# A change to a kernel

A Trainium2 kernel in raw Bass. Each change is traced through the code before it is run; then its result is given, and at the end why.

## The inputs

From the reference program:

~~~python
kernel_name = 'mk_perceiver_d2_seqx_r4_9c1bb4'
~~~

The reference program's inputs, by name, type and shape:

~~~text
x: float32 [1, 256, 512]
ctx_2048: float32 [1, 4096, 512]
mask_BxS2_bk0: bool [1, 4096]
L0_attn_wq: float32 [512, 512]
L0_attn_wk: float32 [512, 512]
L0_attn_wv: float32 [512, 512]
L0_attn_wo: float32 [512, 512]
L0_ffn_gate_w: float32 [32, 512]
L0_ffn_w11: float32 [32, 256, 512]
L0_ffn_w33: float32 [32, 256, 512]
L0_ffn_w22: float32 [32, 512, 256]
L0_ffn_sw1: float32 [512, 512]
L0_ffn_sw2: float32 [512, 512]
L0_ffn_sw3: float32 [512, 512]
L1_attn_Wq: float32 [2048, 512]
L1_attn_bq: float32 [2048]
L1_attn_Wk: float32 [512, 512]
L1_attn_bk: float32 [512]
L1_attn_Wv: float32 [512, 512]
L1_attn_bv: float32 [512]
L1_attn_Wo: float32 [512, 2048]
L1_attn_bo: float32 [512]
L1_attn_key_weights: float32 [32]
L1_ffn_gate_w: float32 [512, 8]
L1_ffn_w_gate: float32 [8, 512, 352]
L1_ffn_w_up: float32 [8, 512, 352]
L1_ffn_w_down: float32 [8, 352, 512]
L1_ffn_sw_gate: float32 [512, 704]
L1_ffn_sw_up: float32 [512, 704]
L1_ffn_sw_down: float32 [704, 512]
~~~

## The kernel

This version passes the check below. Parts that the changes do not touch are left out, as marked.

~~~python
from contextlib import ExitStack
import concourse.bass as bass
from concourse import mybir
F32 = mybir.dt.float32
BF16 = mybir.dt.bfloat16
F32R = mybir.dt.float32r
ALU = mybir.AluOpType
ACT = mybir.ActivationFunctionType
AX = mybir.AxisListType
P = 128
T = 256
TA = T // P
D = 512
DC = D // P
S2 = 4096
EPS = 1e-5
HIGHEST = 3.4e38
SR = 6
WU = 2 * DC * P + D
XH = 16
XC = T // XH
XS = S2 * D // T
XT = XS // P
XHA = P // XC
XSCALE = 0.25
KR = 3 * XC + 2
# ... lines 27 to 41 stand in the diff
FIRST_BUSY = 18
class Count:
    def __init__(self, sem):
        self.sem, self.n = sem, 0
    def inc(self, ins, by=1):
        ins.then_inc(self.sem, by)
        self.n += by
        return self.n
def size(dt):
    return 2 if dt == BF16 else 1 if dt == mybir.dt.uint8 else 4
class Area:
    def __init__(self, nc, lo, hi):
        self.nc, self.base, self.hi = nc, lo, hi
    def at(self, kib, name, shape, dt=F32):
        n = size(dt)
        for d in shape[1:]:
            n *= d
        assert self.base + kib * 1024 + n <= self.hi, (name, kib, n)
        self.end = kib + n / 1024
        return self.nc.alloc_sbuf_tensor_at(name, shape, dt, offset=self.base + int(kib * 1024))
class Shared:
    pass
class Gates:
    pass
def setup(nc, ctx):
    g = Shared()
    g.nc = nc
    def sb(name, shape, dt=F32):
        return ctx.enter_context(nc.sbuf_tensor(name, shape, dt))
    def sem(name):
        return ctx.enter_context(nc.semaphore(name))
    g.sem = sem
    g.bank = ctx.enter_context(nc.psum_tensor("bank", [P, 8, 512], F32))
    g.ident = sb("ident", [P, P])
    g.identb = sb("identb", [P, P], BF16)
    g.X = sb("X", [P, TA, D])
    g.xn = sb("xn", [P, TA, D])
    g.xnT = sb("xnT", [P, DC, T])
    g.stats = sb("stats", [P, TA, 6])
    g.mv = sb("mv", [P, TA, 2])
    g.rstd = sb("rstd", [P, TA, 1])
    g.var = sb("var", [P, TA, 1])
    g.std = sb("std", [P, TA, 1])
    g.small = sb("head_sums", [P, 8, 2])
    g.rden = sb("head_rden", [P, 4, 2])
    g.warm = sb("warm", [P, 1])
    g.arena_size = 184 * 1024
    slab = ctx.enter_context(nc.sbuf_tensor("slab", [P, g.arena_size // 4], F32))
    g.slab = slab
    base = nc.sbuf_base - g.arena_size
    g.area = Area(nc, base, base + g.arena_size)
    g.ident_ready = sem("ident_ready")
    g.dve_step = Count(sem("dve_step"))
    g.var_ready = sem("var_ready")
    g.std_ready = sem("std_ready")
    g.xn_ready = sem("xn_ready")
    g.xn_turned = sem("xn_turned")
    g.xnT_ready = sem("xnT_ready")
    g.stage = 0
    return g
def norm_dve(g, dve, k, link):
    nc = g.nc
    for a in range(TA):
        ins = nc.vector.bn_stats(g.stats[:, a, :], g.X[:, a, :])
    link(ins)
    for a in range(TA):
        ins = nc.vector.bn_aggr(g.mv[:, a, :], g.stats[:, a, :])
    link(ins)
    nc.vector.tensor_scalar(g.var[:, :, :], g.mv[:, :, 1:2], EPS, None, ALU.add).then_inc(g.var_ready, 1)
    dve.wait_ge(g.std_ready, k + 1)
    link(nc.vector.reciprocal(g.rstd[:, :, :], g.std[:, :, :]))
    if k == 0:
        for a in range(TA):
            ins = nc.vector.tensor_scalar(g.std[:, a, :], g.rstd[:, a, :], g.rstd[:, a, :], None, ALU.mult)
        link(ins)
        for a in range(TA):
            ins = nc.vector.tensor_scalar(g.std[:, a, :], g.std[:, a, :], -0.5, g.var[:, a, :], ALU.mult, ALU.mult)
        link(ins)
        for a in range(TA):
            ins = nc.vector.tensor_scalar(g.rstd[:, a, :], g.std[:, a, :], 1.5, g.rstd[:, a, :], ALU.add, ALU.mult)
        link(ins)
    else:
        link(nc.vector.tensor_tensor(g.std[:, :, :], g.rstd[:, :, :], g.rstd[:, :, :], ALU.mult))
        link(nc.vector.scalar_tensor_tensor(out=g.std[:, :, :], in0=g.std[:, :, :], scalar=-0.5, in1=g.var[:, :, :],
                                            op0=ALU.mult, op1=ALU.mult))
        link(nc.vector.scalar_tensor_tensor(out=g.rstd[:, :, :], in0=g.std[:, :, :], scalar=1.5, in1=g.rstd[:, :, :],
                                            op0=ALU.add, op1=ALU.mult))
    for a in range(TA):
        nc.vector.tensor_scalar(g.xn[:, a, :], g.X[:, a, :], g.mv[:, a, 0:1], g.rstd[:, a, :],
                                ALU.subtract, ALU.mult).then_inc(g.xn_ready, 1)
def norm_act(g, act, k):
    act.wait_ge(g.ident_ready, 2)
    g.nc.scalar.activation(g.warm[:, :], g.ident[:, 0:1], ACT.Sqrt)
    act.wait_ge(g.var_ready, k + 1)
    g.nc.scalar.activation(g.std[:, :, :], g.var[:, :, :], ACT.Sqrt).then_inc(g.std_ready, 1)
def norm_turn_act(g, act, k):
    for a in range(TA):
        act.wait_ge(g.xn_turned, TA * (k - 1) + a + 1)
        g.nc.scalar.copy(g.xnT[:, :, a * P:a * P + P],
                         g.bank[:, 6 + a, :].rearrange("p (d t) -> p d t", d=DC)).then_inc(g.xnT_ready, 1)
def keep_busy(g, times, b):
    wide = g.identb[:, :].unsqueeze(1).to_broadcast([P, 4, P])
    for i in range(times):
        g.nc.tensor.matmul(g.bank[:, b, :], g.identb[:, :], wide, start=True, stop=True)
def norm_turn_pe(g, pe, k):
    keep_busy(g, 8, 5)
    for a in range(TA):
        pe.wait_ge(g.xn_ready, TA * k + a + 1)
        for d in range(DC):
            ins = g.nc.tensor.transpose(g.bank[:, 6 + a, d * P:d * P + P], g.xn[:, a, d * P:d * P + P], g.ident[:, :])
        ins.then_inc(g.xn_turned, 1)
    keep_busy(g, 5, 5)
def cross_attention_0(g, x, ctx_rows, ctx_vt, first_loads):
    nc, sem, bank, ident, X, xn = g.nc, g.sem, g.bank, g.ident, g.X, g.xn
    dve_step = g.dve_step
    at = g.area.at
    kst = at(32, "kst", [P, 2, XK], F32R)
    qst = at(64, "qst", [P, XH, D], F32R)
    probs = at(96, "probs", [P, PR, 512])
    vraw = at(120, "vraw", [P, 2, XT, XC])
    vext = at(128, "vext", [P, 2, XT, 2 * XC])
    kraw = at(144, "kraw", [P, 2, 1024])
    ksplit = at(152, "ksplit", [P, 2, 1024], F32R)
    qsplit = at(160, "qsplit", [P, 2, TA, D], F32R)
    nd = [at(32, "nd0", [P, 4, 2, D]), at(144, "nd1", [P, 4, 2, D])]
    osb = at(168, "osb", [P, 2, D])
    pm = at(172, "pm", [P, 2, 4, 8])
    negmax = at(172.25, "negmax", [P, 2, 4])
# ... lines 170 to 177 stand in the diff
    kraw_loaded = [sem("kraw_loaded0"), sem("kraw_loaded1")]
    vraw_loaded = [sem("vraw_loaded0"), sem("vraw_loaded1")]
    split_step = sem("split_step")
    split_stored = sem("split_stored")
    first_high_stored = sem("first_high_stored")
    stack_lo = [sem("stack_lo0"), sem("stack_lo1")]
    stack_hi = [sem("stack_hi0"), sem("stack_hi1")]
    const_set = sem("const_set")
    v_ready = sem("v_ready")
    qsplit_ready = sem("qsplit_ready")
    pre_scores = sem("pre_scores")
    pre_reduced = sem("pre_reduced")
    negmax_ready = sem("negmax_ready")
    nsplit_step = sem("nsplit_step")
    negmax_turned = sem("negmax_turned")
    negmax_stacked = sem("negmax_stacked")
    scores = sem("scores")
    probs_ready = sem("probs_ready")
    pv_done = sem("pv_done")
    o_copied = sem("o_copied")
    o_stored = [sem("o_stored0"), sem("o_stored1")]
    nd_loaded = [sem("nd_loaded0"), sem("nd_loaded1")]
# ... lines 200 to 211 stand in the diff
        @block.sync
        def _(sp):
            def load_raw(h):
                sp.dma_start(kraw[:, h % 2, :], ctx_rows[h]).then_inc(kraw_loaded[h % 2], 16)
            def load_v(h):
                sp.dma_start(vraw[:, h % 2], ctx_vt[h]).then_inc(vraw_loaded[h % 2], 16)
            def load_nd(h):
                r = XC * (h % XHA)
                sp.dma_start(nd[h // XHA][r:r + XC].rearrange("c g k t -> c (g k) t"),
                             oscratch[h].rearrange("(q c) t -> c q t", c=XC)).then_inc(nd_loaded[h // XHA], 16)
            def store_split(h):
                sp.wait_ge(split_step, 2 * h + 2)
                sp.dma_start(kscratch[h].rearrange("k p n -> p k n"), ksplit[:, :, :].bitcast(F32)).then_inc(split_stored, 16)
            def load_rows(h, half, rows):
                row, part = rows
                keys = kscratch[h, part].rearrange("(c s) n -> c (s n)", c=XC)
                for j in range(2):
                    lo = half * XK // 2
                    sp.dma_start(kst[64 * j + row:64 * j + row + XC, h % 2, lo:lo + XK // 2].bitcast(F32),
                                 keys[:, j * XK + lo:j * XK + lo + XK // 2]).then_inc([stack_lo, stack_hi][half][h % 2], 16)
            def load_stack(h, half):
                if half == 0:
                    sp.wait_ge(split_stored, 16 * h + 16)
                if h >= 2:
                    sp.wait_ge(scores, XT * (h - 2) + XT // 2 * (half + 1))
                for rows in K_ROWS:
                    load_rows(h, half, rows)
            def load_q(h):
                for row, part in Q_ROWS:
# ... lines 241 to 248 stand in the diff
            sp.wait_ge(split_step, 2)
            sp.dma_start(kscratch[0, 1], ksplit[:, 1, :].bitcast(F32)).then_inc(split_stored, 16)
            sp.wait_ge(first_high_stored, 16)
            load_rows(0, 0, K_ROWS[0])
            load_rows(0, 0, K_ROWS[2])
            sp.wait_ge(split_stored, 16)
            load_rows(0, 0, K_ROWS[1])
            sp.wait_ge(stack_lo[0], 192)
            load_stack(0, 1)
            sp.wait_ge(qsplit_ready, 4)
            for h in range(XH):
                if h < XH - 1:
# ... lines 261 to 275 stand in the diff
                if h < XH - 2:
                    sp.wait_ge(split_step, 2 * h + 2)
                    load_raw(h + 2)
                    sp.wait_ge(v_ready, h + 1)
                    load_v(h + 2)
                if 3 <= h < 7:
                    first_loads(sp, h - 3)
            sp.wait_ge(o_stored[0], 16 * XH // 2)
            sp.wait_ge(nd_set, 2)
            load_nd(XH - 2)
            sp.wait_ge(scores, XT * (XH - 1))
            for h in range(XHA):
                load_nd(h)
        @block.gpsimd
        def _(pool):
            for j in range(2):
                nc.gpsimd.memset(qst[64 * j + 32:64 * j + 34, 0, :].bitcast(F32), 0.0).then_inc(const_set, 1)
            pool.wait_ge(const_set, 2)
            nc.gpsimd.memset(ident[:, :], 0.0).then_inc(g.ident_ready, 1)
            pool.wait_ge(g.ident_ready, 1)
            nc.gpsimd.affine_select(out=ident[:, :], in_=ident[:, :], compare_op=ALU.not_equal, fill=1.0, base=0,
                                    pattern=[[-1, P]], channel_multiplier=1).then_inc(g.ident_ready, 1)
            pool.wait_ge(g.ident_ready, 2)
            for j in range(2):
                nc.gpsimd.memset(kst[64 * j + 32:64 * j + 34, 0, 0:XK // 2].bitcast(F32), 1.0).then_inc(const_set, 1)
            pool.wait_ge(const_set, 4)
            def split(h):
                pool.wait_ge(kraw_loaded[h % 2], h // 2 * 16 + 16)
                if h > 0:
                    pool.wait_ge(split_stored, 16 * h)
                    if h == 1:
                        pool.wait_ge(first_high_stored, 16)
                    nc.gpsimd.tensor_copy(ksplit[:, 0, :], kraw[:, h % 2, :]).then_inc(split_step, 1)
                pool.wait_ge(split_step, 2 * h + 1)
                nc.gpsimd.tensor_tensor(ksplit[:, 1, :], kraw[:, h % 2, :], ksplit[:, 0, :].bitcast(F32),
                                        ALU.subtract).then_inc(split_step, 1)
            def values(h):
                pool.wait_ge(vraw_loaded[h % 2], h // 2 * 16 + 16)
                if h >= 2:
                    pool.wait_ge(pv_done, XG * (h - 1))
                nc.gpsimd.tensor_copy(vext[:, h % 2, :, 0:XC], vraw[:, h % 2]).then_inc(v_ready, 1)
            split(0)
            pool.wait_ge(qsplit_ready, 4)
            pool.wait_ge(split_step, 2)
            for j in range(2):
                nc.gpsimd.memset(kst[64 * j + 32:64 * j + 34, 0, XK // 2:XK].bitcast(F32), 1.0).then_inc(const_set, 1)
            pool.wait_ge(const_set, 6)
            split(1)
            pool.wait_ge(split_step, 4)
            for j in range(2):
                nc.gpsimd.memset(kst[64 * j + 32:64 * j + 34, 1, :].bitcast(F32), 1.0).then_inc(const_set, 1)
# ... lines 327 to 336 stand in the diff
            values(0)
# ... lines 338 to 349 stand in the diff
                if h < XH - 2:
                    split(h + 2)
        @block.vector
        def _(dve):
            def link(ins):
                dve.wait_ge(dve_step.sem, dve_step.inc(ins))
            dve.wait_ge(x_loaded, 16)
            norm_dve(g, dve, 0, link)
            for a in range(TA):
                dve.wait_ge(g.xn_ready, a + 1)
# ... lines 360 to 378 stand in the diff
            rows = ident[:, :].rearrange("p (e c) -> p c e", e=4)
            nc.vector.memset(select[:, 0, 0:XC], 0.0)
            nc.vector.tensor_reduce(select[:, 0, XC:], rows[:, 0:XC, :], AX.X, ALU.add)
            for n in range(2):
                ins = nc.vector.tensor_reduce(select[:, 1, n * XC:n * XC + XC], rows[:, XC:, :], AX.X, ALU.add)
            ins.then_inc(nd_set, 1)
            for a in (1, 0):
                dve.wait_ge(nd_loaded[a], 16 * (XHA - a))
                for q in range(1, 4):
                    link(nc.vector.tensor_tensor(nd[a][:, 0], nd[a][:, 0], nd[a][:, q], ALU.add))
                link(nc.vector.reciprocal(nd[a][:, 1, 1, :], nd[a][:, 0, 1, :]))
                link(nc.vector.tensor_tensor(nd[a][:, 0, 0, :], nd[a][:, 0, 0, :], nd[a][:, 1, 1, :], ALU.mult))
                link(nc.vector.tensor_tensor(X[:, a, :], X[:, a, :], nd[a][:, 0, 0, :], ALU.add))
            dve.wait_ge(last_summed, 1)
            link(nc.vector.reciprocal(last_rden[96:P, :], bank[96:P, 0, :]))
            dve.wait_ge(last_summed, 2)
            link(nc.vector.tensor_tensor(last_num[96:P, :], bank[96:P, 1, :], last_rden[96:P, :], ALU.mult))
            nc.vector.tensor_tensor(X[96:P, 1, :], X[96:P, 1, :], last_num[96:P, :], ALU.add).then_inc(x_final, 1)
            dve.wait_ge(x_final, 1)
        @block.scalar
        def _(act):
            def copy_o(h):
                act.wait_ge(pv_done, XG * (h + 1))
# ... lines 402 to 410 stand in the diff
            nc.scalar.copy(ksplit[:, 0, :], kraw[:, 0, :]).then_inc(split_step, 1)
            act.wait_ge(g.var_ready, 1)
            nc.scalar.activation(g.std[:, :, :], g.var[:, :, :], ACT.Sqrt).then_inc(g.std_ready, 1)
            for row, part in Q_ROWS:
                act.wait_ge(qsplit_ready, part + 1)
# ... lines 416 to 426 stand in the diff
                    nc.scalar.activation(probs[:, (XT * h + n) % PR, :], bank[:, bank_of(h, n), :], ACT.Exp,
                                         scale=XSCALE).then_inc(probs_ready, 1)
                    if n == 4 and h > 0:
                        copy_o(h - 1)
# ... lines 431 to 444 stand in the diff
                    if r == 0:
                        pe.wait_ge(stack_lo[h % 2], 192 * (h // 2 + 1))
                        pe.wait_ge(const_set, 4 if h == 0 else 10)
                    if r == 16:
                        pe.wait_ge(stack_hi[h % 2], 96 * (h // 2 + 1))
                        pe.wait_ge(const_set, 6)
                    if h > 0 or r >= 2:
                        pe.wait_ge(pre_reduced, XP * h + r - 1)
                ins = nc.tensor.matmul(bank[:, 2 * (r % 2) + j, :], qst[64 * j:64 * j + KR, h, tt * P:tt * P + P],
                                       kst[64 * j:64 * j + KR, h % 2, c * 512:c * 512 + 512], start=True, stop=True)
# ... lines 455 to 470 stand in the diff
                cols = slice(D // 2 * half, D // 2 * half + D // 2)
                if half == 0:
                    pe.wait_ge(probs_ready, XT * h + 4 * q + 4)
                    if q == 0:
                        pe.wait_ge(v_ready, h + 1)
                        if h > 0:
                            pe.wait_ge(o_copied, h)
                for e in range(4):
                    n = 4 * q + e
                    ins = nc.tensor.matmul(bank[32 * e:32 * e + 32, 6, cols], vext[:, h % 2, chunk(n), :], probs[:, (XT * h + n) % PR, cols],
                                           start=q == 0 and half == 0, stop=q == XG - 1 and half == 1)
                if half == 1:
                    ins.then_inc(pv_done, 1)
            def pv_group(h, q):
                pe.wait_ge(probs_ready, XT * h + 4 * q + 4)
                if q == 0:
                    pe.wait_ge(v_ready, h + 1)
                    pe.wait_ge(o_copied, h)
                for e in range(4):
                    n = 4 * q + e
                    ins = nc.tensor.matmul(bank[32 * e:32 * e + 32, 6, :], vext[:, h % 2, chunk(n), :], probs[:, (XT * h + n) % PR, :],
                                           start=q == 0, stop=q == XG - 1)
                ins.then_inc(pv_done, 1)
            def late_score(h, n):
                s = n - 2 * LAGP
                if s >= 0:
                    score(h, s)
                elif h > 0:
                    score(h - 1, XT + s)
            def late_values(h, i):
                q, half = divmod(i - LAGP - 1 - PVLAG, 2)
                if q >= 0:
                    pv(h, q, half)
                elif h > 0:
                    pv(h - 1, XG + q, half)
            def keep_busy(times):
                for i in range(times):
                    for j in range(2):
                        nc.tensor.matmul(bank[:, 2 + j, :], qst[64 * j:64 * j + KR, XH - 2, 0:P],
                                         kst[64 * j:64 * j + KR, (XH - 1) % 2, 0:512], start=True, stop=True)
# ... lines 511 to 517 stand in the diff
                    pre(0, r, j)
# ... lines 519 to 543 stand in the diff
                    keep_busy(1)
                late_values(last, i)
            for q in range(XG + VLAG):
                if q < XG:
                    for e in range(4):
                        score(last, 4 * q + e)
                    keep_busy(2 - q % 2)
                if q == 0:
                    late_values(last, LAGP)
                elif q == 1:
                    late_values(last, LAGP + 1)
                    late_values(last, LAGP + 2)
                if q >= VLAG:
                    pv_group(last, q - VLAG)
            pe.wait_ge(nd_set, 3)
            pe.wait_ge(o_copied, XH)
            for n in (1, 0):
                nc.tensor.matmul(bank[96:P, 1 - n, :], select[:, n, :], osb[:, 1, :], start=True, stop=True).then_inc(last_summed, 1)
def self_attention(g, k, name, heads, dk, q_tiles, kv_tile_of, v_col_of, pairs, w, wo_high, wo_rest, table, kw, bias, area_at,
                   turned_sb, late, job_banks, turn_banks, fills, wo_slot, wo_early, w_loaded, tables_loaded, wo_loaded, first_loads, later_loads, ahead):
    nc, sem, bank, X = g.nc, g.sem, g.bank, g.X
    per = P // dk
    NQ = q_tiles * P
    NP = heads // 2
    jobs = [("k", 0, a) for a in range(TA)] + [("v", 0, a) for a in range(TA)]
    jobs += [("q", c, a) for c in range(NQ // 512) for a in range(TA)]
    J = len(jobs)
    EARLY = J - late
    at = lambda kib, what, shape: area_at(kib, f"{name}_{what}", shape)
    qtok = at(0, "qtok", [P, TA, NQ])
    kib = TA * NQ * 4 / 1024
    ktok = at(kib, "ktok", [P, TA, 512])
    vtok = at(kib + 4, "vtok", [P, TA, 512])
    rot = at(kib + 8, "rot", [P, 3, 2, 512])
    qT = at(kib + 20, "qT", [P, q_tiles, T])
    kT = at(2 * kib + 20, "kT", [P, 4, T])
    soft = at(2 * kib + 24, "soft", [P, SR, 3 * P])
    aohi = area_at(0, f"{name}_aohi", [P, q_tiles, T], F32R)
    aolo = area_at(kib + 20, f"{name}_aolo", [P, q_tiles, T], F32R)
    nmax = g.small[:, 0:4]
    denom = g.small[:, 4:8]
    rden = g.rden
    proj_done = sem(name + "_proj_done")
    rot_step = Count(sem(name + "_rot_step"))
    rotated = sem(name + "_rotated")
    v_copied = sem(name + "_v_copied")
    turned = sem(name + "_turned")
    turn_copied = sem(name + "_turn_copied")
    s_ready = sem(name + "_s_ready")
    maxed = sem(name + "_maxed")
    exp_done = sem(name + "_exp_done")
    inverted = sem(name + "_inverted")
    normed = sem(name + "_normed")
    p_turned = sem(name + "_p_turned")
    pt_copied = sem(name + "_pt_copied")
    pv_done = sem(name + "_pv_done")
    ao_hi = sem(name + "_ao_hi")
    ao_lo = sem(name + "_ao_lo")
    wo_hi = sem(name + "_wo_hi")
    wo_lo = sem(name + "_wo_lo")
    out_done = sem(name + "_out_done")
    rot_jobs = [j for j, (kind, c, a) in enumerate(jobs) if kind != "v"]
    v_jobs = [j for j, (kind, c, a) in enumerate(jobs) if kind == "v"]
    RJ = len(rot_jobs)
    RE = RJ - late - (1 if late else 0)
    TE = RE - (1 if late else 0)
    first_ahead, pieces = ahead[4:]
    def ends_tile(m):
        return 0 <= m < NP and (2 * m + 2) % per == 0
    def wo_tile_at(i):
        return i * q_tiles // NP if i < NP and i * q_tiles % NP == 0 else None
    with nc.Block() as block:
        @block.sync
        def _(sp):
            first_loads(sp)
            if later_loads:
                sp.wait_ge(proj_done, J)
                later_loads(sp)
        @block.tensor
        def _(pe):
# ... lines 624 to 642 left out
            def turn(r):
                kind, c, a = jobs[rot_jobs[r]]
                pe.wait_ge(rotated, r + 1)
                if r >= 2:
                    pe.wait_ge(turn_copied, r - 1)
                src = (ktok if kind == "k" else qtok)[:, a, 512 * c:512 * c + 512]
                for f in range(4):
                    ins = nc.tensor.transpose(bank[:, turn_banks[r], f * P:f * P + P], src[:, f * P:f * P + P], g.ident[:, :])
                ins.then_inc(turned, 1)
# ... lines 652 to 664 left out
            def turn_probs(n, fill):
# ... lines 666 to 669 left out
                for f in range(3):
                    ins = nc.tensor.transpose(bank[:, 2 + n % 2, f * P:f * P + P], soft[:, n % SR, f * P:f * P + P], g.ident[:, :])
# ... lines 672 to 700 left out
            for j in range(EARLY):
                may_project(j)
                project(j, range(DC))
                while r < RJ and rot_jobs[r] <= j - 2:
                    turn(r)
                    r += 1
            if not late:
                for r in range(r, RJ):
                    turn(r)
                    keep_busy(g, 6, 7)
            pe.wait_ge(v_copied, TA)
            for i in range(NP + 5):
                if late and 0 <= i - 1 < RJ - TE:
                    turn(TE + i - 1)
# ... lines 715 to 719 left out
                elif i < 3:
# ... lines 721 to 732 left out
        def _(dve):
            def link(ins):
                dve.wait_ge(g.dve_step.sem, g.dve_step.inc(ins))
            norm_dve(g, dve, k, link)
            def rotate(r):
# ... lines 738 to 746 left out
                cos = tab[:, a, 0, :].unsqueeze(1).to_broadcast([P, 512 // dk, dk])
# ... lines 748 to 754 left out
                for t in range(2):
                    s1 = sin[:, :, t].unsqueeze(1).to_broadcast([P, 512 // dk, dk // 2])
# ... lines 757 to 759 left out
                if kind == "q" and kw is not None:
                    n = rot_step.inc(nc.vector.tensor_tensor(rot[:, 0, r % 2, :], rot[:, 0, r % 2, :], rot[:, 1, r % 2, :], ALU.add))
                    dve.wait_ge(rot_step.sem, n)
                    f = kw[:, 512 // dk * c:512 // dk * (c + 1)].unsqueeze(2).to_broadcast([P, 512 // dk, dk])
# ... lines 764 to 827 left out
            if bias is not None:
                for a in range(TA):
                    link(nc.vector.tensor_tensor(X[:, a, :], X[:, a, :], bias["o"], ALU.add))
            for a in range(TA):
                dve.wait_ge(out_done, a + 1)
                link(nc.vector.tensor_tensor(X[:, a, :], X[:, a, :], bank[:, 6 + a, :], ALU.add))
        @block.scalar
        def _(act):
            norm_act(g, act, k)
            norm_turn_act(g, act, k)
            def copy_turn(r):
# ... lines 839 to 841 left out
                nc.scalar.copy(dst[:, 4 * c:4 * c + 4, a * P:a * P + P],
# ... lines 843 to 850 left out
            def copy_turned(n):
# ... lines 852 to 854 left out
                nc.scalar.copy(turned_sb[n % 4][:, :], bank[:, 2 + n % 2, 0:3 * P]).then_inc(pt_copied, 1)
            def high_ao(m):
                q = 2 * m // per
                act.wait_ge(pv_done, 2 * m + 2)
                nc.scalar.copy(aohi[:, q, :], bank[:, 4 + q % 2, 0:T]).then_inc(ao_hi, 1)
            def high_ahead(piece):
# ... lines 861 to 864 left out
                ins = nc.scalar.copy(rings.hi[k][j][:, cols], raw[k][:, j, cols])
                if half == 1:
                    ins.then_inc(rings.w_hi, 1)
            def high_wo(q):
# ... lines 869 to 873 left out
                nc.scalar.copy(wo_high[:, wo_slot(q), :], w["o"][:, q, :]).then_inc(wo_hi, 1)
# ... lines 875 to 906 left out
def experts(g, k, name, E, width, choose, gate_w, gate_loaded, raw, raw_loaded, wall, cb, parts_at, rings, AHEAD, DONE,
            first_loads, later_loads, out=None):
    nc, sem, bank, X = g.nc, g.sem, g.bank, g.X
# ... lines 910 to 912 left out
    at = lambda kib, what, shape, dt=F32: g.area.at(kib, f"{name}_{what}", shape, dt)
# ... lines 914 to 970 left out
    def place(s, j):
        return (U * s + j) % 4
# ... lines 973 to 977 left out
    def cut_high(act, n, s, j):
# ... lines 979 to 982 left out
        nc.scalar.copy(hi[s % R][j][:, :], raw[s % 2][:, j, :]).then_inc(w_hi, 1)
# ... lines 984 to 987 left out
    with nc.Block() as block:
# ... lines 989 to 996 left out
        def _(sp):
# ... lines 998 to 1006 left out
            if out is not None:
                out_stored = sem("out_stored")
                for a in range(TA):
                    sp.wait_ge(x_summed, a + 1)
                    sp.dma_start(out[a * P:a * P + P], X[:, a, :]).then_inc(out_stored, 16)
                sp.wait_ge(out_stored, 16 * TA)
        @block.tensor
        def _(pe):
# ... lines 1015 to 1024 left out
            def down(n, s, j, last=False):
                u, r = n * U + j, rows[j]
                b = place(s, j)
                dn = 2 * DC * P
                pe.wait_ge(act_ready, u + 1)
                for a in range(TA):
                    for p, (l, w) in enumerate(((ahi, hi[s % R][j]), (alo, hi[s % R][j]), (ahi, lo[s % R][j]))):
                        ins = nc.tensor.matmul(bank[:, 4 + a, :], l[0:r, b, a * P:a * P + P], w[0:r, dn:dn + D],
                                               start=isinstance(n, int) and n == 0 and j == 0 and p == 0, stop=last and p == 2,
                                               skip_group_check=True)
                ins.then_inc(down_done, 1)
            def step(n, s, j):
                b, u, r = place(s, j), n * U + j, rows[j]
# ... lines 1038 to 1047 left out
                if isinstance(n, int) and u == AHEAD - 2:
                    pe.wait_ge(c_ready, 1)
                    for a in range(TA):
                        ins = nc.tensor.transpose(bank[0:E, 7, a * P:a * P + P], gates.c[:, a, :], g.ident[:, :])
# ... lines 1052 to 1054 left out
                elif not (isinstance(n, int) and n == 0):
# ... lines 1056 to 1058 left out
            down(N - 1, (N - 1) % 4, U - 1, last=True)
        @block.scalar
        def _(act):
# ... lines 1062 to 1068 left out
            nc.scalar.copy(xhi[:, :, :], g.xnT[:, :, :]).then_inc(x_hi, 1)
# ... lines 1070 to 1078 left out
            def step(n, s, j):
                b, u, r = place(s, j), n * U + j, rows[j]
# ... lines 1081 to 1087 left out
                nc.scalar.copy(ahi[0:r, b, :], acts[0:r, b % 2, :]).then_inc(act_hi, 1)
# ... lines 1089 to 1092 left out
        def _(dve):
            def link(ins):
                dve.wait_ge(g.dve_step.sem, g.dve_step.inc(ins))
# ... lines 1096 to 1103 left out
            def gate():
                dve.wait_ge(z_ready, 1)
                if choose == "softmax":
                    link(nc.vector.tensor_copy(G.z[:, :, :], bank[:, 6, 0:TA * E].rearrange("p (a e) -> p a e", a=TA)))
                    link(nc.vector.tensor_reduce(G.one[:, :, :], G.z[:, :, :], AX.X, ALU.max))
                    nc.vector.tensor_tensor(G.t[:, :, :], G.z[:, :, :], G.one[:, :, :].to_broadcast([P, TA, E]),
                                            ALU.subtract).then_inc(gate_in, 1)
                    dve.wait_ge(gate_exp, 1)
                    link(nc.vector.tensor_reduce(G.one[:, :, :], G.s[:, :, :], AX.X, ALU.add))
                    link(nc.vector.reciprocal(G.one[:, :, :], G.one[:, :, :]))
                    link(nc.vector.tensor_tensor(G.s[:, :, :], G.s[:, :, :], G.one[:, :, :].to_broadcast([P, TA, E]), ALU.mult))
# ... lines 1115 to 1119 left out
                def keep_top(out, val, n, top):
# ... lines 1121 to 1123 left out
                    least = G.m8[:, :, top - 1:top].to_broadcast([P, TA, n])
                    nc.vector.tensor_tensor(gt, val[:, :, :], least, ALU.is_gt)
                    link(nc.vector.tensor_tensor(eq, val[:, :, :], least, ALU.is_equal))
                    link(nc.vector.tensor_reduce(G.one[:, :, :], gt, AX.X, ALU.add))
                    for a in range(TA):
                        link(nc.vector.tensor_tensor_scan(G.pre[:, a, 0:n], g.ones[:, 0:n], G.eq[:, a, 0:n], 0.0, ALU.mult, ALU.add))
                    link(nc.vector.tensor_tensor(pre, pre, G.one[:, :, :].to_broadcast([P, TA, n]), ALU.add))
# ... lines 1131 to 1136 left out
                else:
                    link(nc.vector.tensor_reduce(G.g8[:, :, :], G.z[:, :, :].rearrange("p a (g e) -> p a g e", g=8), AX.X, ALU.max))
# ... lines 1139 to 1141 left out
                    for op, row in ((ALU.mult, G.m), (ALU.add, G.g8)):
                        for a in range(TA):
                            link(nc.vector.tensor_tensor(z4[:, a], z4[:, a], row[:, a, :].unsqueeze(2).to_broadcast([P, 8, 4]), op))
                    keep_top(G.r[:, :, :], G.z, E, 6)
                    link(nc.vector.tensor_tensor(G.c[:, :, :], G.s[:, :, :], G.r[:, :, :], ALU.mult))
                    link(nc.vector.tensor_reduce(G.one[:, :, :], G.c[:, :, :], AX.X, ALU.add))
                    link(nc.vector.reciprocal(G.one[:, :, :], G.one[:, :, :]))
                    link(nc.vector.tensor_tensor(G.c[:, :, :], G.c[:, :, :], G.one[:, :, :].to_broadcast([P, TA, E]), ALU.mult))
# ... lines 1150 to 1153 left out
            def step(n, s, j):
                b, u, r = place(s, j), n * U + j, rows[j]
# ... lines 1156 to 1177 left out
            for a in range(TA):
                nc.vector.tensor_tensor(X[:, a, :], X[:, a, :], bank[:, 4 + a, :], ALU.add).then_inc(x_summed, 1)
            dve.wait_ge(x_summed, TA)
def cross_attention_1(g, k, ctxT, ctxT_loaded, ctx_chunks, mask, first_loads, later_loads):
    nc, sem, bank, X = g.nc, g.sem, g.bank, g.X
    at = g.area.at
# ... lines 1184 to 1224 left out
    with nc.Block() as block:
# ... lines 1226 to 1237 left out
        def _(pe):
# ... lines 1239 to 1251 left out
            def turn(i):
                pe.wait_ge(exp_done, TA * (i * MP // MI) + TA)
                if i >= 2:
                    pe.wait_ge(p_lo, i - 1)
                for t in range(2):
                    for a in range(TA):
                        ins = nc.tensor.transpose(bank[:, 4 + i % 2, t * T + a * P:t * T + a * P + P],
                                                  pr[:, a, (2 * i + t) * P:(2 * i + t + 1) * P], g.ident[:, :])
                ins.then_inc(p_turned, 1)
# ... lines 1261 to 1273 left out
            for i in range(MI + 1):
                if i < MI:
                    turn(i)
# ... lines 1277 to 1279 left out
        def _(dve):
            def link(ins):
                dve.wait_ge(g.dve_step.sem, g.dve_step.inc(ins))
# ... lines 1283 to 1297 left out
            for c in range(MC):
# ... lines 1299 to 1303 left out
                if c == 3:
                    link(nc.vector.tensor_reduce(okay[:, :], mb[:, :], AX.X, ALU.max))
# ... lines 1306 to 1309 left out
            link(nc.vector.tensor_reduce(nmx[:, :], pmx[:, :, :], AX.X, ALU.max))
            nc.vector.tensor_scalar(nmx[:, :], nmx[:, :], -SC, None, ALU.mult).then_inc(maxed, 1)
            for i in range(MI):
# ... lines 1313 to 1317 left out
                elif i % 2 and 3 <= i < MI - 1:
                    cut_rest(MC + (i + 1) // 2)
            link(nc.vector.tensor_reduce(den[:, :], sums[:, :, :], AX.X, ALU.add))
# ... lines 1321 to 1323 left out
            for a in range(TA):
                link(nc.vector.scalar_tensor_tensor(out=X[:, a, :], in0=bank[:, 6 + a, :], scalar=den[:, a:a + 1],
                                                    in1=X[:, a, :], op0=ALU.mult, op1=ALU.add))
        @block.scalar
        def _(act):
            def cut_high(c):
# ... lines 1330 to 1333 left out
                elif c >= MC + 2:
                    act.wait_ge(pv_done, 2 * (c - MC - 1))
                nc.scalar.copy(whi[c % 2][:, :, :], x[:, :, :]).then_inc(w_hi, 1)
# ... lines 1337 to 1343 left out
            for a in range(TA):
                act.wait_ge(g.xn_turned, TA * (k - 1) + a + 1)
                nc.scalar.copy(xhi[:, :, a * P:a * P + P],
# ... lines 1347 to 1351 left out
            for i in range(MI):
# ... lines 1353 to 1355 left out
                nc.scalar.copy(phi[:, i % 4].rearrange("p t n -> p (t n)"), bank[:, 4 + i % 2, :]).then_inc(p_hi, 1)
# ... lines 1357 to 1359 left out
                elif i % 2:
# ... lines 1361 to 1372 left out
        sem, at = g.sem, g.area.at
# ... lines 1374 to 1454 left out
def kernel(**inputs):
# ... lines 1456 to 1494 left out
    arrays = {
        "x": v["x"].reshape(T, D),
        "ctx_rows": ctx.reshape(XH, P, 1024),
        "ctx_vt": c(ctx.reshape(XH, XC, XT, P).transpose(0, 3, 2, 1)),
# ... lines 1499 to 1522 left out
    ins = {n: nc.dram_tensor(n, a.shape, mybir.dt.from_np(a.dtype), kind="ExternalInput").ap() for n, a in arrays.items()}
# ... lines 1524 to 1527 left out
~~~

## The check

Each version is built for the chip and then run in the instruction-level simulator with its race detector on. The run must end, and the outputs must be finite and agree with the reference within bounds. A version can fail by a data race, a semaphore race, a deadlock, NaN or inf, wrong values, a read of memory that it has not written, or a refusal by the build. The simulator fills memory that was never written with NaN and refuses most reads of bytes that still belong to an earlier tile.

## Change 1, to the kernel above

~~~diff
--- before.py
+++ after.py
@@ -27,15 +27,12 @@
 XK = XS // 2
 XP = XT // 2
 XG = XT // 4
-XSLOTS = XT + 1
 PR = 12
 K_ROWS = [(0, 0), (XC, 1), (2 * XC + 2, 0)]
 Q_ROWS = [(0, 0), (XC, 0), (2 * XC + 2, 1)]
-NSW = 98
 LAGP = 7
 PVLAG = 2
-TURN_UNIT = 4
-TURN_AT = 2 * (XP + TURN_UNIT - LAGP)
+FIRST_V = LAGP + 1 + PVLAG
 S_BANKS = [4, 5, 7]
 LAST_BANKS = [0, 1, 4, 5, 7]
 VLAG = 2
@@ -170,8 +167,8 @@
     select = at(174.625, "select", [P, 2, 2 * XC])
     last_num = at(176, "last_num", [P, D])
     last_rden = at(178, "last_rden", [P, D])
-    identr = at(172.5, "identr", [P, P], F32R)
-    nsplit = at(173, "nsplit", [P, 4, NSW], F32R)
+    nsplit = at(172.5, "nsplit", [P, 2, 32], F32R)
+    nturned = at(172.75, "nturned", [P, 2, 32], F32R)
     kscratch = nc.dram_tensor("kscratch", [XH, 2, P, 1024], F32, kind="Internal").ap()
     oscratch = nc.dram_tensor("oscratch", [XH, P, D], F32, kind="Internal").ap()
     x_loaded = sem("x_loaded")
@@ -200,12 +197,10 @@
     nd_set = sem("nd_set")
     last_summed = sem("last_summed")
     x_final = sem("x_final")
-    def place(n):
-        return n if n < TURN_AT else n + 1
-    def s_bank(h, slot):
-        return S_BANKS[(XSLOTS * h + slot) % 3]
+    def s_bank(h, n):
+        return S_BANKS[(XT * h + n) % 3]
     def bank_of(h, n):
-        return LAST_BANKS[n % len(LAST_BANKS)] if h == XH - 1 else s_bank(h, place(n))
+        return LAST_BANKS[n % len(LAST_BANKS)] if h == XH - 1 else s_bank(h, n)
     def chunk(n):
         return n % 2 * (XT // 2) + n // 2
     with nc.Block() as block:
@@ -241,8 +236,11 @@
                     for j in range(2):
                         sp.dma_start(qst[64 * j + row:64 * j + row + XC, h, :].bitcast(F32),
                                      qsplit[XC * (h % XHA):XC * (h % XHA) + XC, part, h // XHA, :].bitcast(F32)).then_inc(stack_lo[h % 2], 16)
-            sp.dma_start(X[:, :, :], x.rearrange("(a p) d -> p a d", p=P)).then_inc(x_loaded, 16)
-            load_raw(0)
+            def stack_negmax(h):
+                sp.wait_ge(negmax_turned, h + 1)
+                for w in range(2):
+                    sp.dma_start(qst[32 + w:97 + w:64, h, :].bitcast(F32).rearrange("j (t q c) -> j q t c", t=4, q=4),
+                                 nturned[4 * w:P:8, h % 2, :].bitcast(F32).unsqueeze(0).to_broadcast([2, 16, 32])).then_inc(negmax_stacked, 16)
             load_raw(1)
             sp.wait_ge(split_step, 1)
             sp.dma_start(kscratch[0, 0], ksplit[:, 0, :].bitcast(F32)).then_inc(first_high_stored, 16)
@@ -261,15 +259,19 @@
                     store_split(h + 1)
                     load_stack(h + 1, 0)
                     load_q(h + 1)
+                    if h > 0:
+                        stack_negmax(h)
                     load_stack(h + 1, 1)
                 if h == 0:
                     load_v(0)
                     load_v(1)
+                    stack_negmax(0)
                 if h == XH - 1:
                     sp.wait_ge(o_stored[0], 16 * (XH // 2 - 1))
                     sp.wait_ge(o_stored[1], 16 * (XH // 2 - 1))
                     for n in range(XHA, XH - 2):
                         load_nd(n)
+                    stack_negmax(h)
                 if h > 0:
                     sp.wait_ge(o_copied, h)
                     sp.dma_start(oscratch[h - 1], osb[:, (h - 1) % 2, :]).then_inc(o_stored[(h - 1) % 2], 16)
@@ -327,10 +329,8 @@
             for j in range(2):
                 nc.gpsimd.memset(qst[64 * j + 32:64 * j + 34, 1:XH, :].bitcast(F32), 0.0).then_inc(const_set, 1)
             pool.wait_ge(const_set, 10)
-            nc.gpsimd.tensor_copy(identr[:, :], ident[:, :]).then_inc(g.ident_ready, 1)
+            nc.gpsimd.tensor_copy(g.identb[:, :], ident[:, :]).then_inc(g.ident_ready, 1)
             pool.wait_ge(g.ident_ready, 3)
-            nc.gpsimd.tensor_copy(g.identb[:, :], ident[:, :]).then_inc(g.ident_ready, 1)
-            pool.wait_ge(g.ident_ready, 4)
             nc.gpsimd.memset(nsplit[:, :, :].bitcast(F32), 0.0).then_inc(const_set, 1)
             nc.gpsimd.memset(vext[:, :, :, XC:], 1.0).then_inc(const_set, 1)
             pool.wait_ge(const_set, 12)
@@ -338,12 +338,11 @@
             pool.wait_ge(v_ready, 1)
             for h in range(XH):
                 pool.wait_ge(negmax_ready, h + 1)
-                if h > 0:
-                    pool.wait_ge(negmax_turned, h)
-                both = negmax[:, h % 2, :].unsqueeze(2).to_broadcast([P, 4, 2])
-                nc.gpsimd.tensor_copy(nsplit[:, :, 32:97:64], both).then_inc(nsplit_step, 1)
+                if h >= 2:
+                    pool.wait_ge(negmax_turned, h - 1)
+                nc.gpsimd.tensor_copy(nsplit[:, h % 2, 0:32:8], negmax[:, h % 2, :]).then_inc(nsplit_step, 1)
                 pool.wait_ge(nsplit_step, 2 * h + 1)
-                nc.gpsimd.tensor_tensor(nsplit[:, :, 33:98:64], both, nsplit[:, :, 32:97:64].bitcast(F32),
+                nc.gpsimd.tensor_tensor(nsplit[:, h % 2, 4:32:8], negmax[:, h % 2, :], nsplit[:, h % 2, 0:32:8].bitcast(F32),
                                         ALU.subtract).then_inc(nsplit_step, 1)
                 if h < XH - 1:
                     values(h + 1)
@@ -360,19 +359,21 @@
                 nc.vector.tensor_copy(qsplit[:, 0, a], xn[:, a, :]).then_inc(qsplit_ready, 1)
                 dve.wait_ge(qsplit_ready, 2 * a + 1)
                 nc.vector.tensor_tensor(qsplit[:, 1, a], xn[:, a, :], qsplit[:, 0, a].bitcast(F32), ALU.subtract).then_inc(qsplit_ready, 1)
-            def stack_negmax(h):
-                dve.wait_ge(negmax_turned, h + 1)
-                nc.vector.tensor_copy(qst[96:98, h, :], bank[96:98, s_bank(h - 1, TURN_AT), :]).then_inc(negmax_stacked, 1)
+            def turn_negmax(h):
+                dve.wait_ge(nsplit_step, 2 * h + 2)
+                if h >= 2:
+                    dve.wait_ge(negmax_stacked, 32 * (h - 1))
+                nc.vector.transpose(nturned[:, h % 2, :], nsplit[:, h % 2, :]).then_inc(negmax_turned, 1)
             for h in range(XH):
                 for r in range(XP):
-                    if h >= 1 and r == TURN_UNIT:
-                        stack_negmax(h - 1)
+                    if h >= 1 and r == 1:
+                        turn_negmax(h - 1)
                     dve.wait_ge(pre_scores, XP * h + r + 1)
                     nc.vector.tensor_reduce(pm[:, h % 2, r % 4, r // 4:r // 4 + 1], bank[:, 2 * (r % 2):2 * (r % 2) + 2, :],
                                             AX.XY, ALU.max).then_inc(pre_reduced, 1)
                 dve.wait_ge(pre_reduced, XP * (h + 1))
                 nc.vector.tensor_reduce(negmax[:, h % 2, :], pm[:, h % 2], AX.X, ALU.max, negate=True).then_inc(negmax_ready, 1)
-            stack_negmax(XH - 1)
+            turn_negmax(XH - 1)
             dve.wait_ge(split_stored, 16 * XH)
             nc.vector.memset(nd[1][96:P, :, 0, :], 0.0).then_inc(nd_set, 1)
             nc.vector.memset(nd[1][96:P, :, 1, :], 1.0).then_inc(nd_set, 1)
@@ -402,9 +403,6 @@
                 if h >= 2:
                     act.wait_ge(o_stored[h % 2], h // 2 * 16)
                 nc.scalar.copy(osb[:, h % 2, :], bank[:, 6, :]).then_inc(o_copied, 1)
-            def stack_negmax(h):
-                act.wait_ge(negmax_turned, h + 1)
-                nc.scalar.copy(qst[32:34, h, :], bank[32:34, s_bank(h - 1, TURN_AT), :]).then_inc(negmax_stacked, 1)
             act.wait_ge(g.ident_ready, 2)
             nc.scalar.activation(g.warm[:, :], ident[:, 0:1], ACT.Sqrt)
             act.wait_ge(kraw_loaded[0], 16)
@@ -416,11 +414,8 @@
                 for j in range(2):
                     nc.scalar.dma_start(qst[64 * j + row:64 * j + row + XC, 0, :].bitcast(F32),
                                         qsplit[0:XC, part, 0, :].bitcast(F32)).then_inc(stack_lo[0], 16)
-            stack_negmax(0)
             for h in range(XH):
                 for n in range(XT):
-                    if n == TURN_AT and h < XH - 1:
-                        stack_negmax(h + 1)
                     act.wait_ge(scores, XT * h + n + 1)
                     if n % 4 == 0 and not (h == 0 and n < PR):
                         act.wait_ge(pv_done, XG * h + n // 4 + 1 - PR // 4)
@@ -431,14 +426,6 @@
             copy_o(XH - 1)
         @block.tensor
         def _(pe):
-            def turn(h):
-                pe.wait_ge(nsplit_step, 2 * h + 2)
-                if h > 0:
-                    pe.wait_ge(probs_ready, XT * (h - 1) + TURN_AT - 2)
-                for tt in range(4):
-                    ins = nc.tensor.matmul(bank[0:NSW, s_bank(h - 1, TURN_AT), tt * P:tt * P + P], nsplit[:, tt, :], identr[:, :],
-                                           start=True, stop=True)
-                ins.then_inc(negmax_turned, 1)
             def pre(h, r, j):
                 c, tt = r // 4, r % 4
                 if j == 1:
@@ -455,16 +442,14 @@
                 if j == 0:
                     ins.then_inc(pre_scores, 1)
             def score(h, n):
-                m, j, slot = n // 2, n % 2, place(n)
+                m, j = n // 2, n % 2
                 if n == 0:
-                    pe.wait_ge(negmax_stacked, 2 * h + 2)
+                    pe.wait_ge(negmax_stacked, 32 * (h + 1))
                 if h == XH - 1:
                     if n >= 2:
                         pe.wait_ge(probs_ready, XT * h + n + 1 - len(LAST_BANKS))
-                elif slot == TURN_AT + 3:
-                    pe.wait_ge(negmax_stacked, 2 * h + 4)
-                elif h > 0 or slot >= 3:
-                    pe.wait_ge(probs_ready, XT * h + (slot if slot < TURN_AT + 3 else slot - 1) - 2)
+                elif h > 0 or n >= 3:
+                    pe.wait_ge(probs_ready, XT * h + n - 2)
                 nc.tensor.matmul(bank[:, bank_of(h, n), :], kst[64 * j:64 * j + KR, h % 2, m * P:m * P + P],
                                  qst[64 * j:64 * j + KR, h, :], start=True, stop=True).then_inc(scores, 1)
             def pv(h, q, half):
@@ -511,7 +496,7 @@
             def first_busy(times, h):
                 for i in range(times):
                     for j in range(2):
-                        nc.tensor.matmul(bank[:, 4 + j, :], qst[64 * j:64 * j + KR, h, 0:P], kst[64 * j:64 * j + KR, h, 0:512],
+                        nc.tensor.matmul(bank[:, 4 + j, :], kst[64 * j:64 * j + KR, h, 0:P], kst[64 * j:64 * j + KR, h, 0:512],
                                          start=True, stop=True)
             for r in range(XP):
                 for j in (1, 0):
@@ -519,25 +504,23 @@
                 if r >= FIRST_BUSY:
                     first_busy(3, 0)
             pe.wait_ge(const_set, 12)
-            pe.wait_ge(g.ident_ready, 3)
             for h in range(XH - 1):
                 for i in range(XP):
-                    if i == TURN_UNIT:
-                        turn(h)
                     for e in range(2):
                         late_score(h, 2 * i + e)
                         pre(h + 1, i, 1 - e)
+                        if e == 0 and i == FIRST_V + 1:
+                            late_values(h, FIRST_V)
                     if h == 0 and i < LAGP:
                         first_busy(3, 1)
                     elif h == 0 and i < LAGP + 1 + PVLAG:
                         for n in range(2):
                             nc.tensor.matmul(bank[:, 6, :], qst[0:KR, 1, 0:P], kst[0:KR, 1, 0:512], start=True, stop=True)
-                    late_values(h, i)
+                    if i != FIRST_V:
+                        late_values(h, i)
             last = XH - 1
             pe.wait_ge(pre_reduced, XP * XH)
             for i in range(LAGP):
-                if i == TURN_UNIT:
-                    turn(last)
                 for e in range(2):
                     late_score(last, 2 * i + e)
                 if i % 2 == 0:
~~~

### Trace

1. The hunks in order:
 - Constants: `XSLOTS`, `NSW`, `TURN_UNIT`, `TURN_AT` go; `FIRST_V = LAGP + 1 + PVLAG` = 10 arrives.
 - SBUF: `identr` and the wide `nsplit` go; `nsplit` [P,2,32] at 172.5 KiB and `nturned` [P,2,32] at 172.75 KiB.
 - Banks: `place` goes; `s_bank` counts `XT * h + n`.
 - Sync, helpers: the load of `X` with `x_loaded` and the call `load_raw(0)` go; `stack_negmax(h)` arrives, with two DMAs from `nturned` to `qst` and `negmax_stacked` +16 each.
 - Sync, loop: calls of `stack_negmax` for every h.
 - Pool: the `identr` copy goes, `identb` takes ident_ready 3; the split of negmax writes columns 0,8,16,24 and 4,12,20,28 of `nsplit[:, h % 2]`.
 - DVE: `turn_negmax` transposes `nsplit` to `nturned`.
 - ACT: `stack_negmax` and its calls go.
 - PE: `turn` goes; `score` waits change; `first_busy` takes `kst` as stationary; `late_values` is moved at i = 10; the ident_ready wait goes.

2. Sizes: XC = 16, XS = 4096*512/256 = 8192, XT = 64, XK = 4096, XP = 32, XG = 16, KR = 50. `nsplit` takes 2*32*4 = 256 bytes, 172.5 to 172.75 KiB; `nturned` 172.75 to 173. `negmax` is 32 bytes at 172.25, and `select` starts at 174.625. No overlap among these.

3. Do removed names survive? `XSLOTS`, `place`, `TURN_AT`, `TURN_UNIT`, `NSW` and `identr` were used by `s_bank`, `bank_of`, `turn`, both old `stack_negmax` functions, the Pool copies, the `nsplit` allocation, `score` and the loops of DVE, ACT and PE; each is rewritten or removed. No use is left in the printed code.

4. The sync helper hunk. The lines removed are `sp.dma_start(X[:, :, :], x.rearrange("(a p) d -> p a d", p=P)).then_inc(x_loaded, 16)` and `load_raw(0)`. Question: does anything else raise `x_loaded` or make the first increment of `kraw_loaded[0]`? `x_loaded = sem("x_loaded")` is local to `cross_attention_0`, whose code is all in print between listing and diff. The only other use is `dve.wait_ge(x_loaded, 16)`. Scalar's only DMAs are the `qsplit` to `qst` ones, raising `stack_lo[0]`. Pool starts no DMA. `first_loads(sp, h - 3)` runs only at h = 3 to 6 and does not receive this semaphore. So `x_loaded` stays 0.

5. `kraw_loaded[0]` is raised by `load_raw(h)` for even h only. The calls left are `load_raw(1)`, which raises `kraw_loaded[1]`, and `load_raw(h + 2)` in the h loop; its first even one is `load_raw(2)` at h = 0. Could that stand in for the missing one? Sync first runs `load_raw(1)` and then `sp.wait_ge(split_step, 1)`, before the loop. `split_step` 1 comes from ACT: `nc.scalar.copy(ksplit[:, 0, :], kraw[:, 0, :]).then_inc(split_step, 1)`, behind a wait on `kraw_loaded[0]` for 16. ACT stands at 0 of 16; sync stands at 0 of 1. `load_raw(2)` lies behind sync's wait. The cycle is closed.

6. The other engines at that point. Pool sets constants and ident, reaches `split(0)` and stops at `kraw_loaded[0]` for 16. DVE stops at `x_loaded` for 16 as its first wait. PE's first `pre(0, 0, 1)` waits on `stack_lo[0]` for 192; the sync DMAs for it lie behind `split_step`, and ACT's lie behind the same stopped ACT stream. All five stop. No engine reads unwritten memory before stopping: ACT's Sqrt on `ident[:, 0:1]` follows ident_ready 2, and Pool's memsets are writes.

7. The new DMA, in case the build refuses earlier. Destination `qst[32 + w:97 + w:64, h, :]` is partitions 32+w and 96+w, viewed [2,4,4,32]; source `nturned[4 * w:P:8, h % 2, :]` is 16 partitions, broadcast to [2,16,32]. Both hold 2*512 elements, but the ranks differ: 4 against 3. Whether the builder asks for equal shapes is not settled by the printed lines. The source puts its partition step behind a zero-step leading dim; the Trainium skill's DMA page warns that a non-leading dim stepping partitions in SBUF mis-addresses on the chip. Whether the simulator models this is not visible. This stays an open hazard, not a certain one.

8. Does the mapping hold? A VectorE transpose works on 32x32 blocks, as the skill's VectorE page states. Block q gives `nturned[32q + i, c] = nsplit[32q + c, i]`. Partition 4w + 8k has q = k // 4 and column 8(k % 4) + 4w, which is t = k % 4, high part for w = 0 and low for w = 1. Order (q, t, c) matches `j q t c`; rows 32/33 and 96/97 receive high and low. The mapping is right.

9. Waits of the new chain: `turn_negmax(h)` waits for `nsplit_step` 2h+2, and for h >= 2 for `negmax_stacked` 32(h-1), the total after heads 0 to h-2, so its slot was read. Pool refills slot h % 2 after `negmax_turned` h-1, head h-2's transpose. `score(h, 0)` waits for 32(h+1). Trips h = 0, 2 and 15 give 32, 96 and 512. Sync's two DMAs of a head follow its `negmax_turned` wait. These counts are consistent.

10. `const_set` totals 2+2+2+2+2 = 10 and then 12, the value that PE and Pool await. `identb` at ident_ready 3 is matched by `pool.wait_ge(g.ident_ready, 3)`; other printed waits on that semaphore ask for 2 or less.

11. PE banks: with n running on, `s_bank` cycles over banks 4, 5, 7, and score n waits for `probs_ready` XT*h + n - 2, the exp of score n-3, in the same bank. At h = 1, n = 0 this is 62, score 61 of head 0; (64 - 61) = 3, the same slot. This closes. The move at i = 10 places `late_values(h, 10)` in trip 11, before `late_values(h, 11)`, so the order of `pv` is kept.

12. Weighing: the rotations and counts of the new path close, and step 7 leaves a lesser risk of a build refusal over the DMA's shapes. Ahead of everything at run time stands the loss of the two first loads. On every schedule `x_loaded` and `kraw_loaded[0]` remain 0, so DVE, ACT, Pool, sync and PE stop before any score is made. The forecast is a hang.

Verdict before the run: it deadlocks (chance of passing: 2 in 100).

### Result

The version was refused by the build.

~~~text
ValueError: Cannot broadcast partition dimension for SBTensorHandle or PSumTensorHandle
  line 1416, in perceiver: cross_attention_0(g, ins["x"], ins["ctx_rows"], ins["ctx_vt"], loads_a)
  line 207, in cross_attention_0: @block.sync
  line 268, in _: stack_negmax(0)
  line 243, in stack_negmax: nturned[4 * w:P:8, h % 2, :].bitcast(F32).unsqueeze(0).to_broadcast([2, 16, 32])).then_inc(negmax_stacked, 16)
~~~

## Trying a fix

The message refuses `to_broadcast([2, 16, 32])` inside `stack_negmax(0)`: `nturned` lies in SBUF, and `unsqueeze(0)` makes the leading dim the one to be repeated. The change added that line. Step 7 doubted this source but expected a rank mismatch. A repair must bring partitions 32q + 8t + 4w of `nturned` to rows 32 + w and 96 + w with partitions leading on each SBUF side. A scratch in DRAM supplies that: four stores of [32, 32] place block q in columns 32q, and two loads of [2, 4, 128] read it reordered. A wait on 64 per head separates them. The change also dropped the load of `X` and `load_raw(0)`, as steps 4 and 5 found; both must return, or the engines stop.

~~~diff
--- before.py
+++ after.py
@@ -172,4 +172,5 @@
     kscratch = nc.dram_tensor("kscratch", [XH, 2, P, 1024], F32, kind="Internal").ap()
     oscratch = nc.dram_tensor("oscratch", [XH, P, D], F32, kind="Internal").ap()
+    nscratch = nc.dram_tensor("nscratch", [XH, 32, P], F32, kind="Internal").ap()
     x_loaded = sem("x_loaded")
     kraw_loaded = [sem("kraw_loaded0"), sem("kraw_loaded1")]
@@ -188,4 +189,5 @@
     nsplit_step = sem("nsplit_step")
     negmax_turned = sem("negmax_turned")
+    negmax_stored = sem("negmax_stored")
     negmax_stacked = sem("negmax_stacked")
     scores = sem("scores")
@@ -239,7 +241,14 @@
             def stack_negmax(h):
                 sp.wait_ge(negmax_turned, h + 1)
-                for w in range(2):
-                    sp.dma_start(qst[32 + w:97 + w:64, h, :].bitcast(F32).rearrange("j (t q c) -> j q t c", t=4, q=4),
-                                 nturned[4 * w:P:8, h % 2, :].bitcast(F32).unsqueeze(0).to_broadcast([2, 16, 32])).then_inc(negmax_stacked, 16)
+                for q in range(4):
+                    sp.dma_start(nscratch[h, :, 32 * q:32 * q + 32],
+                                 nturned[32 * q:32 * q + 32, h % 2, :].bitcast(F32)).then_inc(negmax_stored, 16)
+                sp.wait_ge(negmax_stored, 64 * (h + 1))
+                turned_rows = nscratch[h].rearrange("(t w s) e -> s w t e", w=2, s=4)
+                for j in range(2):
+                    sp.dma_start(qst[64 * j + 32:64 * j + 34, h, :].bitcast(F32).rearrange("w (t e) -> w t e", t=4),
+                                 turned_rows[0]).then_inc(negmax_stacked, 16)
+            sp.dma_start(X[:, :, :], x.rearrange("(a p) d -> p a d", p=P)).then_inc(x_loaded, 16)
+            load_raw(0)
             load_raw(1)
             sp.wait_ge(split_step, 1)
~~~

No SBUF operand is broadcast any more, shapes match on both sides, and each head still adds 32 to `negmax_stacked`, so the waits of DVE and PE keep their meaning. The wait for 64(h + 1) orders the loads after all four stores. The restored loads remove the deadlock. The scratch is in DRAM, so SBUF does not grow. Remaining risks are the transpose of F32R tiles, never yet built, and one more semaphore. Chance of passing: 77 in 100.

The patched version was refused by the build.

~~~text
DOES NOT COMPILE: (StreamTranspose: I-1066)Source Kernel "kernel:"File "kernel.py",line 375 [INTERNAL_ERROR] [NCC_IXCG864] ISA check failed
 6# 0x000055EE590A059B in bin/walrus_driver
[cut]
~~~

### A second try, on top of the first

The refusal over `to_broadcast` is gone: the build now traces the whole kernel and reaches code generation, where a second fault shows that the first one hid. `StreamTranspose: I-1066` at line 375 fails the ISA check. The only vector transpose printed is the change's `nc.vector.transpose` in `turn_negmax`, and both its operands, `nsplit` and `nturned`, are allocated as F32R. The message does not name the field, and its tail is cut; the dtype is the likely cause, since the shape is whole 32 by 32 blocks on 128 partitions. A transpose only moves bits, so a view of both operands as F32 supplies what is needed. Pool must still write `nsplit` as F32R, which rounds the high part, so the allocation stays and the view goes on this instruction.

~~~diff
--- before.py
+++ after.py
@@ -373,5 +373,5 @@
                 if h >= 2:
                     dve.wait_ge(negmax_stacked, 32 * (h - 1))
-                nc.vector.transpose(nturned[:, h % 2, :], nsplit[:, h % 2, :]).then_inc(negmax_turned, 1)
+                nc.vector.transpose(nturned[:, h % 2, :].bitcast(F32), nsplit[:, h % 2, :].bitcast(F32)).then_inc(negmax_turned, 1)
             for h in range(XH):
                 for r in range(XP):
~~~

Both operands become plain 4-byte F32 views of the same bytes, so the rounded high and low parts arrive unchanged, and the DMAs already read `nturned` as F32. Slots, counts and waits stay as they were: 64 stored and 32 stacked per head. The risk left is that the check objected to something other than the dtype, or that a race shows in the first simulated run of the new path. Chance of passing: 82 in 100.

The patched version passed the check.

The run confirms that with both transpose operands viewed as F32, everything else unchanged, the build accepts the instruction and the check passes; it was not run on a chip. The patch cures the faults for the check. It gives up the direct SBUF-to-SBUF DMA: sync now waits for four stores per head. The restored loads were not tested alone. The first try says that step 7 "expected a rank mismatch"; step 7 did find the ranks unequal, 4 against 3, but it forecast no refusal over them and called the need for equal shapes "not settled by the printed lines". The first try's "No SBUF operand is broadcast any more" holds for the DMAs of `stack_negmax` only: `wide` in `keep_busy`, for one, is still an SBUF broadcast, along a free dim.

## Why change 1 failed

The builder does not let the partition dim of an SBUF or PSUM operand be repeated, and `unsqueeze(0)` turns the new leading dim into that one. The rule comes from the message; a likely ground is on the Trainium skill's DMA page, that the partition of an SBUF-side DMA access pattern is taken from dim 0 only.

The runs give a second rule: the ISA check refused the vector transpose on F32R operands and accepted it on F32 views of the same bytes.

Before the change neither rule came into play here. PE's `turn` put the parts on rows 32, 33, 96 and 97 of a PSUM bank by matmul, and ACT and DVE copied them to the same rows of `qst`, with no DMA and no vector transpose.

On a chip. The build refuses this version, so no program exists and nothing reaches a chip.

On a chip. The build refuses this version, so no program exists and nothing reaches a chip.

The trace in hindsight. Step 7 reached the right operand and left it open: it compared ranks 4 against 3. It saw the zero-step leading dim that `unsqueeze(0).to_broadcast([2, 16, 32])` makes, but it called the partition hazard one for the chip and did not ask whether the builder lets dim 0 of an SBUF tensor be broadcast. Other broadcasts printed from the passing code, such as `g.identb[:, :].unsqueeze(1).to_broadcast([P, 4, P])`, keep dim 0 at P. With the DMA page's rule on dim 0, the new one was visibly the odd case.

Step 12 then ranked a run-time deadlock first, although a refusal at build comes before any run, so its forecast of a hang was wrong. The deadlock of steps 4 to 6 stands by the code but was not run; the patched version restores both loads.

Steps 2 and 8 are right in their sums and mapping; neither tests whether the DMA can be expressed. Step 8 also did not ask whether the transpose accepts F32R operands, which the build refused next.

To carry over. When a change uses `unsqueeze(0)` or a broadcast on an SBUF or PSUM operand, check first that dim 0 of the operand is still the plain partition step, and for a newly used instruction check the dtype of its operands, before tracing waits that only a built program can reach.
